# A change to a kernel

A Trainium2 kernel in Tile. Each change is traced through the code before it is run; then its result is given, and at the end why.

## The inputs

From the reference program:

~~~python
kernel_name = 'mk_gps_d4_gnn_r16_1f8160'
~~~

The reference program's inputs, by name, type and shape:

~~~text
x: float32 [3125, 256]
src: int32 [50000]
dst: int32 [50000]
edge_weight: float32 [50000]
L0_gnn_W: float32 [256, 256]
L0_gnn_att_src: float32 [4, 64]
L0_gnn_att_dst: float32 [4, 64]
L0_gnn_bias: float32 [256]
L0_gnn_gamma: float32 [256]
L0_gnn_beta: float32 [256]
L0_mix_w_qkv: float32 [256, 768]
L0_mix_b_qkv: float32 [768]
L0_mix_kln_g: float32 [32]
L0_mix_kln_b: float32 [32]
L0_mix_vln_g: float32 [32]
L0_mix_vln_b: float32 [32]
L0_mix_w1: float32 [256, 256]
L0_mix_b1: float32 [256]
L0_mix_w2: float32 [256, 256]
L0_mix_b2: float32 [256]
L0_ffn_gate_w: float32 [256, 8]
L0_ffn_gate_b: float32 [8]
L0_ffn_W1: float32 [8, 256, 512]
L0_ffn_b1: float32 [8, 512]
L0_ffn_W2: float32 [8, 512, 256]
L0_ffn_b2: float32 [8, 256]
L1_gnn_c1_w1: float32 [256, 256]
L1_gnn_c1_b1: float32 [256]
L1_gnn_c1_w2: float32 [256, 256]
L1_gnn_c1_b2: float32 [256]
L1_gnn_c1_g: float32 [256]
L1_gnn_c1_b: float32 [256]
L1_gnn_bn1_g: float32 [256]
L1_gnn_bn1_b: float32 [256]
L1_gnn_c2_w1: float32 [256, 256]
L1_gnn_c2_b1: float32 [256]
L1_gnn_c2_w2: float32 [256, 256]
L1_gnn_c2_b2: float32 [256]
L1_gnn_c2_g: float32 [256]
L1_gnn_c2_b: float32 [256]
L1_gnn_bn2_g: float32 [256]
L1_gnn_bn2_b: float32 [256]
L1_mix_W_qkv: float32 [256, 384]
L1_mix_W_out: float32 [128, 256]
L1_mix_b_out: float32 [256]
L1_ffn_Wg: float32 [256, 8]
L1_ffn_bg: float32 [8]
L1_ffn_bias: float32 [8]
L1_ffn_W1: float32 [8, 256, 512]
L1_ffn_b1: float32 [8, 512]
L1_ffn_W2: float32 [8, 512, 256]
L1_ffn_b2: float32 [8, 256]
L2_gnn_W: float32 [256, 256]
L2_gnn_att_src: float32 [8, 32]
L2_gnn_att_dst: float32 [8, 32]
L2_gnn_bias: float32 [256]
L2_gnn_gamma: float32 [256]
L2_gnn_beta: float32 [256]
L2_mix_W_qkv: float32 [256, 768]
L2_mix_b_qkv: float32 [768]
L2_mix_W_out: float32 [256, 256]
L2_mix_b_out: float32 [256]
L2_ffn_attention_mask: float32 [8, 1, 1, 256]
L2_ffn_wr: float32 [256, 1]
L2_ffn_br: float32 [1]
L2_ffn_w1: float32 [256, 1024]
L2_ffn_b1: float32 [1024]
L2_ffn_w2: float32 [1024, 256]
L2_ffn_b2: float32 [256]
L3_gnn_W1: float32 [256, 512]
L3_gnn_b1: float32 [512]
L3_gnn_W2: float32 [512, 512]
L3_gnn_b2: float32 [512]
L3_gnn_W3: float32 [512, 256]
L3_gnn_b3: float32 [256]
L3_mix_wq: float32 [256, 256]
L3_mix_wk: float32 [256, 256]
L3_mix_wv: float32 [256, 256]
L3_mix_wo: float32 [256, 256]
L3_mix_bo: float32 [256]
L3_mix_ln_k_g: float32 [64]
L3_mix_ln_k_b: float32 [64]
L3_mix_ln_v_g: float32 [64]
L3_mix_ln_v_b: float32 [64]
L3_ffn_Wr: float32 [256, 8]
L3_ffn_br: float32 [8]
L3_ffn_ln_g: float32 [8, 256]
L3_ffn_ln_b: float32 [8, 256]
L3_ffn_W1: float32 [8, 256, 1024]
L3_ffn_b1: float32 [8, 1024]
L3_ffn_W2: float32 [8, 1024, 256]
L3_ffn_b2: float32 [8, 256]
~~~

## The kernel

This version passes the check below. Parts that the changes do not touch are left out, as marked.

~~~python
import math
from contextlib import ExitStack
import concourse.bass as bass
import concourse.tile as tile
from concourse import bass_isa, mybir
from concourse._compat import with_exitstack
from concourse.masks import make_identity
F32 = mybir.dt.float32
BF16 = mybir.dt.bfloat16
I32 = mybir.dt.int32
AF = mybir.ActivationFunctionType
ALU = mybir.AluOpType
AX = mybir.AxisListType
ET = mybir.EngineType
PSUM = bass.MemoryType.PSUM
DRAM = bass.MemoryType.DRAM
P = 128
N = 3125
D = 256
NB = 25
NP = NB * P
LAST = N - (NB - 1) * P
BB = 5
E = 50000
EP, EC = 125, 400
NC = 391
NS = 416
# ... lines 28 to 33 stand in the diff
QS = NS // 4
SUPER = [(s, min(512, NP - s)) for s in range(0, NP, 512)]
IN_RANGE = "a block is how many of 24 comparisons hold: 0..24"
EXPERT_RANGE = "an expert is how many of 7 comparisons hold: 0..7"
PLACE_RANGE = "an expert's first row, and at most 24 blocks more"
def bc(ap, shape):
    idx, full = [], []
    own = list(ap.shape)
    for n in shape:
        if n is None:
            idx.append(slice(None))
            full.append(own.pop(0))
        else:
            idx.append(None)
            full.append(n)
    assert not own
    return ap[tuple(idx)].to_broadcast(full)
class Net:
    def __init__(self, ctx, tc, a, out):
# ... lines 53 to 55 left out
        self.dram = ctx.enter_context(tc.tile_pool(name="dram", bufs=1, space=DRAM))
        self.ident = c.tile([P, P], F32, name="ident")
        make_identity(nc, self.ident)
        self.cols = c.tile([P, P], F32, name="cols")
        nc.gpsimd.iota(self.cols, pattern=[[1, P]], base=0, channel_multiplier=0,
                       allow_small_or_imprecise_dtypes=True)
        self.row = c.tile([P, 1], F32, name="row")
        nc.gpsimd.iota(self.row, pattern=[[0, 1]], base=0, channel_multiplier=1,
                       allow_small_or_imprecise_dtypes=True)
        self.before = c.tile([P, P], F32, name="before")
        nc.vector.tensor_scalar(self.before, self.cols, self.row, None, op0=ALU.is_lt)
        self.earlier = c.tile([P, P], F32, name="earlier")
        nc.vector.tensor_scalar(self.earlier, self.cols, self.row, None, op0=ALU.is_gt)
        self.real = c.tile([P, 1], F32, name="real")
        nc.vector.tensor_scalar(self.real, self.row, float(LAST), None, op0=ALU.is_lt)
        self.low = c.tile([P, NE, NE], F32, name="low")
        nc.gpsimd.iota(self.low, pattern=[[1, NE], [-1, NE]], base=0, channel_multiplier=0,
                       allow_small_or_imprecise_dtypes=True)
        nc.vector.tensor_scalar(self.low, self.low, 0.0, None, op0=ALU.is_gt)
        self.first = c.tile([P, NE], F32, name="first")
        nc.gpsimd.iota(self.first, pattern=[[NP, NE]], base=1, channel_multiplier=0,
                       allow_small_or_imprecise_dtypes=True)
        self.ones = c.tile([P, P], F32, name="ones")
        nc.vector.memset(self.ones, 1.0)
        self.ones3 = c.tile([3, P], BF16, name="ones3")
# ... lines 81 to 93 stand in the diff
                              a["x"][b * P:(b + BB) * P].rearrange("(t p) f -> p t f", p=P))
    def pool(self, name, bufs, space=None, side=None):
        more = {} if space is None else dict(space=space)
        return self.tc.tile_pool(name=name, bufs=bufs, side=side, reuse_waits="tile", **more)
# ... lines 98 to 111 left out
        self.nc.sync.dma_start(t, bass.AP(tensor=w.tensor, offset=w.offset, ap=[[0, P], [1, n]]))
        return t
    def edges(self):
# ... lines 115 to 119 left out
        self.dl_rows, self.lo_rows, self.hi_rows, self.lo2_rows, self.hi2_rows = (
            self.dram.tile([NS, P], BF16, name=n) for n in ("dl_rows", "lo_rows", "hi_rows", "lo2_rows", "hi2_rows"))
        self.marks = self.rc.tile([QS, 3, 4, P], F32, name="marks")
        self.links = self.rc.tile([NE, 2, NS], F32, name="links")
# ... lines 124 to 130 stand in the diff
            flat = self.a["dst"].rearrange("p c -> (p c)")
            nc.scalar.dma_start(nxt[:EP - 1], flat[1:1 + (EP - 1) * EC].rearrange("(p c) -> p c", c=EC))
# ... lines 133 to 136 left out
            ws = p.tile([EP, EC], F32, name="ws")
# ... lines 138 to 150 left out
            nf = p.tile([EP, EC], F32, name="nf")
# ... lines 152 to 161 left out
            with tc.If(unsorted > 0):
                half = self.dram.tile([E, 4], F32, name="half")
                self.sort_by(rec, P, "low", half)
                with self.pool("again", 1) as ap:
# ... lines 166 to 172 stand in the diff
            at = 4 * (P - 1) + 1
            nc.scalar.dma_start(fl[:, 1, :NC - 1], lv[:NC - 1, at:at + 1].rearrange("c o -> o c"))
            nc.scalar.dma_start(fl[:, 1, NC - 1:], listed[E - 1:E, 1:2])
            fli = p.tile([1, 2, NC], I32, name="fli")
# ... lines 177 to 220 left out
            rows = p.tile([n, 3, 4, P], F32, name="rows")
# ... lines 222 to 246 left out
            for i in range(4):
                nc.tensor.matmul(q[:, i * n:(i + 1) * n], b[:, i:i + 1], self.ident[:n, :n], start=True, stop=True)
            nc.vector.tensor_copy(self.blk, q)
# ... lines 250 to 256 stand in the diff
            after = p.tile([n, 4, P], F32, name="after")
            nc.vector.tensor_scalar(after, dl, float(P), None, op0=ALU.is_ge)
# ... lines 259 to 309 left out
            at = p.tile([P, NB, P], F32, name="at")
# ... lines 311 to 341 left out
            after = p.tile([P, P], F32, name="after")
# ... lines 343 to 355 left out
            at = p.tile([EP, EC], F32, name="at")
# ... lines 357 to 360 left out
                place = p2.tile([EP, EC], F32, name="place")
# ... lines 362 to 392 left out
    def tok(self, q, xT, t, w, cols=slice(None), bias=None):
# ... lines 394 to 422 left out
    def feat(self, q, xT, s, n, w, f0, more=()):
# ... lines 424 to 427 left out
    def norm_group(self, p, ps, b, keep_xn=False, each=None, turn=True):
# ... lines 429 to 439 left out
    def norm_x(self, **how):
        with self.pool("ln", 2) as p, self.pool("ln_ps", 3, PSUM) as ps:
            for b in range(0, NB, BB):
                self.norm_group(p, ps, b, **how)
# ... lines 444 to 456 left out
        at = agg.rearrange("p t w -> p (t w)")[:, bass.ds(self.block_of(t, ET.DVE) * w, w)]
# ... lines 458 to 461 left out
    def gather_sum(self, pool, ps, table, w, agg, weighted=False, steps=None):
# ... lines 463 to 469 left out
                    m = pool.tile([P, n, w], F32, name="msg", bufs=7)
# ... lines 471 to 496 left out
    def source_terms(self, pool, al, H, ase, segm):
        nc, tc = self.nc, self.tc
        kk = 2 if H > 4 else 1
        nh = (NB + kk - 1) // kk
        M = nh * H
        lo, hi = ((self.lo_rows, self.hi_rows), (self.lo2_rows, self.hi2_rows))[kk - 1]
        rows = self.dram.tile([H, NS, P], F32, name=f"terms{H}")
# ... lines 504 to 506 left out
        with self.pool("st", 1) as p, self.pool("st2", 2) as p2, \
# ... lines 508 to 525 left out
            own = p.tile([P, 1], I32, name="own")
# ... lines 527 to 622 left out
            for i in range(4):
                r = p.tile([QS, P, H], F32, name="r", bufs=8 // H)
                for h in range(H):
                    nc.vector.scalar_tensor_tensor(r[:, :, h], later[:, i], ov[:, i, h:h + 1], vals[i][:, h, :],
# ... lines 627 to 633 stand in the diff
        wd = self.a[pre + "W"]
        w = pool.tile([P, 2, D + 2 * H], F32, name=pre + "W")
        nc.sync.dma_start(w[:, :, :D], wd.rearrange("(k p) f -> p k f", p=P))
        att = [self.rows(pool, pre + "att_src"), self.rows(pool, pre + "att_dst")]
        bias, gamma = self.rows(pool, pre + "bias"), self.rows(pool, pre + "gamma")
# ... lines 639 to 645 left out
        agg = pool.tile([P, NB, W], F32, name="agg")
        al = pool.tile([P, 2, NB, H], F32, name="al")
        ase = pool.tile([P, NS, H], F32, name="ase")
# ... lines 649 to 656 left out
        self.source_terms(pool, al[:, 0], H, ase, segm)
        mx = pool.tile([P, NB, H], F32, name="mx")
        for t in range(NB):
            nc.gpsimd.indirect_dma_start(out=mx[:, t, :], out_offset=None, in_=segm,
# ... lines 661 to 681 stand in the diff
        state = {}
        heads = agg[:, :, :D].rearrange("p t (h c) -> p t h c", h=H)
        with ExitStack() as own:
            steps = side(own)
# ... lines 686 to 718 left out
            def fetch(g):
                msg = msgs.tile([P, G, W], F32, name="msg")
                for j in range(G):
                    self.gather(msg[:, j, :D], htab, g * G + j)
                state["msg", g] = msg
            def scale(g):
                msg = state["msg", g]
# ... lines 726 to 732 stand in the diff
            def sums(g):
                oh, msg = state.pop(("oh", g)), state.pop(("msg", g))
# ... lines 735 to 752 left out
            for g in range(ng + 1):
# ... lines 754 to 765 left out
                if g:
# ... lines 767 to 772 stand in the diff
            nc.vector.tensor_copy(deg, agg[:, :, D + H])
        if tiny:
            nc.vector.tensor_scalar(ws, agg[:, :, D:D + H], tiny, None, op0=ALU.add)
            nc.vector.reciprocal(ws, ws)
        else:
            nc.vector.reciprocal(ws, agg[:, :, D:D + H])
# ... lines 779 to 785 stand in the diff
                    for h in range(H):
                        nc.scalar.mul(heads[:, t, h, :], heads[:, t, h, :], ws[:, t, h:h + 1])
            o = agg[:, s, :D]
# ... lines 789 to 810 left out
        nc.vector.tensor_reduce(m, v, axis=AX.X, op=ALU.add)
# ... lines 812 to 822 left out
    def through(self, pool, ps, wT, bd, w, own=False):
# ... lines 824 to 839 left out
    def key_values(self, mw, mp, ps, w, bias, gb, hc, bd, nb=BB):
        nc = self.nc
        ng = 512 // hc
# ... lines 843 to 891 left out
        s3 = sv.rearrange("p k (h c) -> p (k h) c", c=hc)
        nc.vector.tensor_tensor(s3, q[:, :D].rearrange("p (h c) -> p h c", c=hc), gvb, ALU.mult)
        nbv = mw.tile([P, hc], F32, name="nbv")
        nc.vector.tensor_scalar(nbv, bv, float(N), None, op0=ALU.mult)
# ... lines 896 to 908 left out
    def mix0(self, mw, own):
        nc, tc = self.nc, self.tc
        mp = own.enter_context(self.pool("mix2", 2))
        mz = own.enter_context(self.pool("mix1", 1))
        ps = own.enter_context(self.pool("mix_ps", 2, PSUM))
        pre = "L0_mix_"
        w = self.weight(mw, pre + "w_qkv")
        bias = self.row_of_three(mw, pre + "b_kv")
        gb = [self.plain(mw, pre + n) for n in ("kln_g", "kln_b")] + [self.rows(mw, pre + n) for n in ("vln_g", "vln_b")]
        bq, b1 = self.plain(mw, pre + "b_q"), self.plain(mw, pre + "b1")
        w1, w2 = self.weight(mw, pre + "w1"), self.weight(mw, pre + "w2")
        bd = mw.tile([P, 2, P], F32, name="bd")
        def steps():
            self.add_rows(mz, "L0_gnn_beta", "L0_mix_b2")
            wT = self.turned(mz, ps, w, 2, "wT")
            yield from self.key_values(mz, mp, ps, w, bias, gb, 32, bd)
            m = self.through(mz, ps, wT, bd, w1, own=True)
            yield
            q = ps.tile([P, 512], F32, name="mm")
            for j in range(2):
                nc.tensor.matmul(q[:, j:j + 1], bd[:, j, :], bq[:, j:j + 1], start=True, stop=True)
            t = mz.tile([P, 2], F32, name="bqd")
            nc.vector.tensor_copy(t, q[:, :2])
            q = ps.tile([P, 512], F32, name="mm")
            for f in range(2):
                for j in range(2):
                    nc.tensor.matmul(q[:, f:f + 1], w1[:, j, f * P:(f + 1) * P], t[:, j:j + 1],
                                     start=(j == 0), stop=(j == 1))
            nc.vector.tensor_tensor(b1, b1, q[:, :2], ALU.add)
            yield
            for s, n in SUPER:
                h = mp.tile([P, 2, 512], F32, name="h")
                for k in range(2):
                    q = ps.tile([P, 512], F32, name="mm")[:, :n]
                    self.feat(q, self.xT, s, n, m, k * P)
                    nc.scalar.activation(h[:, k, :n], q, AF.Gelu, bias=b1[:, k:k + 1])
                yield
                for i in range(n // P):
                    q = ps.tile([P, 512], F32, name="mm")[:, :D]
                    self.tok(q, h, i, w2)
                    self.add_x(s // P + i, q)
                    yield
        return steps()
    def mix1(self, mw, mp, ps):
        nc = self.nc
        pre = "L1_mix_"
# ... lines 955 to 1000 left out
        ps = own.enter_context(self.pool("mix_ps", 2, PSUM))
        pre = "L2_mix_"
        w, wo = self.weight(mw, pre + "W_qkv"), self.weight(mw, pre + "W_out")
        bias, bq, bv = self.row_of_three(mw, pre + "b_qkv"), self.plain(mw, pre + "b_q"), self.plain(mw, pre + "b_v")
# ... lines 1005 to 1030 left out
                s2 = mp.tile([P, 2], F32, name="s2")
# ... lines 1032 to 1111 left out
        pre = "L3_mix_"
# ... lines 1113 to 1127 left out
    def split3(self, pool, src, n, name):
        nc = self.nc
        f = n // P
        v = pool.tile([P, f], F32, name="spv")
        nc.sync.dma_start(v, src.rearrange("(p f) -> p f", p=P))
        parts = pool.tile([P, 3, f], BF16, name="sp3")
        for k in range(3):
            nc.vector.tensor_copy(parts[:, k, :], v)
            if k < 2:
                nc.vector.tensor_tensor(v, v, parts[:, k, :], ALU.subtract)
# ... lines 1138 to 1150 stand in the diff
        if affine is not None:
            lg, lb = (self.plain(p, pre + n) for n in affine)
        head = whole.enter_context(ExitStack())
# ... lines 1154 to 1170 stand in the diff
                xg = r.tile([P, 2, P], F32, name="xg", bufs=4)
                self.to_T(ps, xn[:, i, :], xg)
# ... lines 1173 to 1200 left out
            at = r.tile([P, BB, 2], F32, name="at")
            last = r.tile([P, BB], F32, name="last")
            nc.vector.tensor_reduce(last, pos, axis=AX.X, op=ALU.max)
            both = r.tile([P, BB], F32, name="both")
# ... lines 1205 to 1212 stand in the diff
            nc.vector.tensor_tensor(c, c, pos, ALU.subtract)
            nc.vector.tensor_reduce(cw[:, b:b + BB, 0], c, axis=AX.X, op=ALU.add)
            for i in range(BB):
                n = LAST if b + i == NB - 1 else P
                for k in range(2):
# ... lines 1218 to 1237 stand in the diff
            nf = r1.tile([P, NE], F32, name="nf")
            nc.vector.tensor_copy(nf, ni)
            zero = r1.tile([P, NE], F32, name="zero")
            nc.vector.memset(zero, 0.0)
# ... lines 1242 to 1257 stand in the diff
            ex = r1.tile([1, ES], F32, name="exf")
            nc.vector.memset(ex, 0.0)
            st0 = r1.tile([1, ES], F32, name="st0")
            nc.vector.memset(st0, 0.0)
            for e in range(1, NE):
                s = st[0:1, e:e + 1]
                nc.vector.scalar_tensor_tensor(ex, sl, s, ex, op0=ALU.is_ge, op1=ALU.add)
                t = r.tile([1, ES], F32, name="stt")
# ... lines 1266 to 1271 stand in the diff
            rows_at = p.tile([1, ES], I32, name="rows_at")
            nc.vector.scalar_tensor_tensor(rows_at, ex, float(NP), sl, op0=ALU.mult, op1=ALU.add)
            head.close()
            lp = whole.enter_context(self.pool("mo2", 1, side="right"))
            b2 = lp.tile([3, NE * D], BF16, name="b2")
            nc.sync.dma_start(b2, b2d)
            with self.pool("sl3", 3) as s3, self.pool("sl2", 2) as s2, \
                    self.pool("pt", 1, PSUM) as pt, \
                    self.pool("ph", 2, PSUM) as ph:
                state = {}
                def load(t):
                    at = nc.values_load(rows_at[0:1, t:t + 1], engines=(ET.SP,), min_val=0,
                                        max_val=NE * NP - P, skip_runtime_bounds_check_because=PLACE_RANGE)
# ... lines 1285 to 1294 stand in the diff
                    xe = s2.tile([P, 2, P], F32, name="xe")
                    if affine is None:
                        nc.vector.tensor_copy(xe, q)
                    else:
# ... lines 1299 to 1328 stand in the diff
                    e = d["e"]
                    q = ph.tile([P, D], F32, name="y")
                    nc.tensor.matmul(q, self.ones3, b2[:, bass.ds(e * D, D)], start=True, stop=False)
# ... lines 1332 to 1359 stand in the diff
        m = pool.tile([P, nb], F32, name="m")
        nc.vector.tensor_reduce(m, lg, axis=AX.X, op=ALU.max)
# ... lines 1362 to 1368 left out
        nc.vector.tensor_reduce(s, e, axis=AX.X, op=ALU.add)
        if guard:
            none = pool.tile([P, nb], F32, name="none")
# ... lines 1372 to 1375 left out
    def top2(self, pool, once, v):
        nc, nb, n = self.nc, v.shape[1], v.shape[2]
        other, own = bc(v, [None, None, n, None]), bc(v, [None, None, None, n])
# ... lines 1379 to 1384 left out
        sel = pool.tile([P, nb, n], F32, name="sel")
        nc.vector.tensor_reduce(sel, gt, axis=AX.X, op=ALU.add)
# ... lines 1387 to 1403 stand in the diff
        mv = pool.tile([P, 2, 2], F32, name=name + "mv")
        for k in range(2):
# ... lines 1406 to 1419 left out
        pre = f"L1_gnn_c{i}_"
        w1, w2 = self.weight(pool, pre + "w1"), self.weight(pool, pre + "w2")
        b1, b2 = self.three_of(pool, pre + "b1"), self.plain(pool, pre + "b2")
        g, be = self.plain(pool, pre + "g"), self.plain(pool, pre + "b")
        tab = self.dram.tile([NP, D], F32, name=pre + "tab")
        agg = pool.tile([P, NB, D], F32, name="agg")
# ... lines 1426 to 1433 left out
        self.gather_sum(pool, ps, tab, D, agg, weighted=True, steps=steps)
# ... lines 1435 to 1456 left out
            hT = gw.tile([P, 2, NP], F32, name="hT")
# ... lines 1458 to 1476 left out
    def ffn(self, *args, **more):
        with ExitStack() as whole:
            route, rest = self.mixture(whole, *args, **more)
            for b in range(0, NB, BB):
# ... lines 1481 to 1487 stand in the diff
        with self.pool("mix", 1) as mw:
            with self.pool("gnn", 1) as gw, self.pool("gnn2", 2) as gp:
                self.gat(Pools(gw, gp, GAT_ONE), "L2_gnn_", 8, 0.0, lambda own: self.mix2(mw, own))
    def ffn2(self):
        nc, tc = self.nc, self.tc
# ... lines 1493 to 1498 stand in the diff
            xn_all = p.tile([P, NB, D], F32, name="xn_all")
            wt = p.tile([P, NB], F32, name="wt")
            wr, br = self.rows(p, pre + "wr"), self.rows(p, pre + "br")
            def each(lp, ps, b, xn):
                nc.scalar.copy(xn_all[:, b:b + BB, :], xn)
                for i in range(BB):
# ... lines 1505 to 1514 left out
            ids = p.tile([P, NB], I32, name="ids")
            back = p.tile([P, NB], I32, name="backs")
            cw = p.tile([P, NB], F32, name="cw")
            with self.pool("rk", 1) as r, self.pool("rk2", 2) as r2, \
# ... lines 1519 to 1528 left out
                base = r.tile([P, 1], I32, name="base")
# ... lines 1530 to 1543 left out
                    ge = r2.tile([P, nd, NB], F32, name="ge")
# ... lines 1545 to 1585 left out
                at = r.tile([P, NB], F32, name="at")
# ... lines 1587 to 1589 left out
                nc.gpsimd.iota(node, pattern=[[P, NB]], base=KS * P, channel_multiplier=1,
                               allow_small_or_imprecise_dtypes=True)
                nc.vector.tensor_tensor(place, place, node, ALU.subtract)
                nc.vector.tensor_tensor(place, place, sel, ALU.mult)
                nc.vector.tensor_tensor(place, place, node, ALU.add)
# ... lines 1595 to 1601 stand in the diff
                tc.add_to_no_dep_group(pre, s.ins)
            with self.pool("ks", 1) as k1, self.pool("ks2", 2) as k2, \
                    self.pool("ks_ps", 2, PSUM) as ps:
                xs = k1.tile([P, KS, D], F32, name="xs")
                sT = k1.tile([P, 2, KS * P], F32, name="sT")
# ... lines 1607 to 1613 stand in the diff
                    n = min(4, KS - t0)
                    h = k2.tile([P, 8, 512], F32, name="h")
                    for c in range(8):
                        q = ps.tile([P, 512], F32, name="h")[:, :n * P]
                        self.feat(q, sT, t0 * P, n * P, w1, c * P)
                        nc.scalar.activation(h[:, c, :n * P], q, AF.Gelu_apprx_tanh, bias=b1[:, c:c + 1])
                    y = k2.tile([P, 4, D], F32, name="y")
                    for i in range(n):
# ... lines 1622 to 1633 stand in the diff
    def gcn3(self):
        nc, tc = self.nc, self.tc
        with self.pool("gnn", 1) as gw, self.pool("gnn2", 2) as gp:
# ... lines 1637 to 1643 left out
            agg = gw.tile([P, NB, 512], F32, name="agg")
# ... lines 1645 to 1695 left out
    def layer3(self):
# ... lines 1697 to 1703 stand in the diff
        o = self.out
# ... lines 1705 to 1711 stand in the diff
        self.long, self.short, self.names = long, short, names
    def tile(self, shape, dtype, name, **more):
        long = name in self.names or name.startswith("L")
        return (self.long if long else self.short).tile(shape, dtype, name=name, **more)
@with_exitstack
def tile_gps(ctx: ExitStack, tc: tile.TileContext, a: dict, out: bass.AP):
    net = Net(ctx, tc, a, out)
# ... lines 1719 to 1726 stand in the diff
            net.xT = xp.tile([P, 2, NP], F32, name="xT")
            net.layer3()
    net.xT = None
    net.ffn3()
    net.store()
def laid_out(inputs):
# ... lines 1733 to 1759 left out
    a["L3_mix_wqkv"] = np.concatenate([a.pop("L3_mix_" + n).T for n in ("wq", "wk", "wv")], axis=1)
    a["L3_mix_wo"] = a["L3_mix_wo"].T
# ... lines 1762 to 1767 stand in the diff
def kernel(**inputs):
# ... lines 1769 to 1774 left out
    for name, v in laid_out(inputs).items():
        arrays[f"in_{name}"] = v
        args[name] = nc.dram_tensor(f"in_{name}", v.shape, _mybir.dt.from_np(v.dtype), kind="ExternalInput").ap()
# ... lines 1778 to 1782 left out
~~~

## The check

Each version is built for the chip and then run in the instruction-level simulator with its race detector on. The run must end, and the outputs must be finite and agree with the reference within bounds. A version can fail by a data race, a semaphore race, a deadlock, NaN or inf, wrong values, a read of memory that it has not written, or a refusal by the build. The simulator fills memory that was never written with NaN and refuses most reads of bytes that still belong to an earlier tile. Tile gives a tile its slot at its first write; tiles of one tag take their slots in the order in which the code first writes them, while other ready work may be reordered; a deadlock over slots is found when the kernel is built.

## Change 1, to the kernel above

~~~diff
--- before.py
+++ after.py
@@ -28,6 +28,8 @@
 G = 4
 NE = 8
 ES = 56
+DX = D + 4
+MARK = 32768
 EPS = 1e-5
 FAR = 1e6
 LOW = -1e30
@@ -81,13 +83,11 @@
         nc.vector.memset(self.ones3, 1.0)
         self.eps = c.tile([P, 1], F32, name="eps")
         nc.vector.memset(self.eps, EPS)
-        self.sent = self.dram.tile([NE * NP, D], F32, name="sent")
-        self.back = self.dram.tile([ES * P, D], F32, name="back")
-        with self.pool("zeros", 1) as zp:
-            zeros = zp.tile([P, 8 * D], F32, name="zeros")
-            nc.gpsimd.memset(zeros, 0.0)
-            for r in range(0, NE * NP, 8 * P):
-                nc.scalar.dma_start(self.sent[r:r + 8 * P].rearrange("(p k) f -> p (k f)", p=P), zeros)
+        self.sent = self.dram.tile([NE * NP, DX], F32, name="sent")
+        self.back = self.dram.tile([2 * NP + NE * NP + 32 * P, D], F32, name="back")
+        self.goes = c.tile([P, NB, 2], F32, name="goes")
+        nc.gpsimd.iota(self.goes, pattern=[[P, NB], [NP, 2]], base=0, channel_multiplier=1,
+                       allow_small_or_imprecise_dtypes=True)
         self.x = c.tile([P, NB, D], F32, name="x")
         for b in range(0, NB, BB):
             nc.sync.dma_start(self.x[:, b:b + BB, :],
@@ -124,7 +124,7 @@
         self.last = self.rc.tile([P, NB], I32, name="last")
         self.none = self.rc.tile([P, NB], F32, name="none")
         listed = self.dram.tile([NC * P, 4], F32, name="listed")
-        with self.pool("edge", 1) as p:
+        with self.pool("edge", 1, side="right") as p:
             dst = p.tile([EP, EC], I32, name="dst")
             nc.sync.dma_start(dst, self.a["dst"])
             nxt = p.tile([EP, EC], I32, name="nxt")
@@ -166,7 +166,7 @@
                     rec2 = ap.tile([EP, EC, 4], F32, name="rec2")
                     nc.sync.dma_start(rec2, half.rearrange("(p c) f -> p c f", c=EC))
                     self.sort_by(rec2, NB, "high", listed)
-        with self.pool("slot", 1) as p, self.pool("slot_ps", 1, PSUM) as ps:
+        with self.pool("slot", 1, side="right") as p, self.pool("slot_ps", 1, PSUM) as ps:
             fl = p.tile([1, 2, NC], F32, name="fl")
             lv = listed.rearrange("(c e) f -> c (e f)", e=P)
             nc.sync.dma_start(fl[:, 0, :], lv[:, 1:2].rearrange("c o -> o c"))
@@ -250,7 +250,7 @@
             self.runs(rows[:, 1], b)
     def runs(self, dl, b):
         nc, tc, n = self.nc, self.tc, QS
-        with self.pool("run", 1) as p, self.pool("run_ps", 1, PSUM) as ps:
+        with self.pool("run", 1, side="right") as p, self.pool("run_ps", 1, PSUM) as ps:
             reset, pen, later = (self.marks[:, i] for i in range(3))
             before = p.tile([n, 4, P], F32, name="before")
             nc.vector.tensor_scalar(before, dl, 0.0, None, op0=ALU.is_lt)
@@ -627,7 +627,7 @@
                                                    op0=ALU.add, op1=ALU.max)
                 nc.sync.dma_start(segm[i * QS * P:(i + 1) * QS * P].rearrange("(t e) h -> t (e h)", e=P),
                                   r.rearrange("t e h -> t (e h)"))
-    def gat(self, pool, pre, H, tiny, side, deg=None, after=None):
+    def gat(self, pool, pre, H, tiny, side, deg=None, after=None, during=None):
         nc, tc = self.nc, self.tc
         C = D // H
         W = D + H + (deg is not None)
@@ -661,21 +661,24 @@
                                          in_offset=bass.IndirectOffsetOnAxis(ap=self.last[:, t:t + 1], axis=0))
         nc.vector.tensor_tensor(mx, mx, bc(self.none, [None, None, H]), ALU.add)
         nc.vector.tensor_tensor(mx, mx, al[:, 0], ALU.max)
-        dm = pool.tile([P, NB, 2, H], F32, name="dm")
+        dm3 = pool.tile([P, NB, 2, H, 3], BF16, name="dm3")
+        ws = pool.tile([P, NB, H], F32, name="ws")
+        once = ExitStack()
+        op = once.enter_context(self.pool("once", 1))
+        dm = op.tile([P, NB, 2, H], F32, name="dm")
         nc.vector.tensor_copy(dm[:, :, 0, :], al[:, 1])
         nc.vector.tensor_tensor(mx, mx, al[:, 1], ALU.add)
         nc.vector.scalar_tensor_tensor(dm[:, :, 1, :], mx, 0.2, mx, op0=ALU.mult, op1=ALU.max)
-        dm3 = pool.tile([P, NB, 2, H, 3], BF16, name="dm3")
-        left = pool.tile([P, NB, 2, H], F32, name="left")
+        left = op.tile([P, NB, 2, H], F32, name="left")
         for i in range(3):
             v = left if i else dm
             nc.vector.tensor_copy(dm3[..., i], v)
             if i < 2:
                 nc.vector.tensor_tensor(left, v, dm3[..., i], ALU.subtract)
-        ws = pool.tile([P, NB, H], F32, name="ws")
         nc.vector.tensor_tensor(ws, al[:, 0], al[:, 1], ALU.add)
         nc.vector.scalar_tensor_tensor(ws, ws, 0.2, ws, op0=ALU.mult, op1=ALU.max)
         nc.vector.tensor_tensor(ws, ws, dm[:, :, 1, :], ALU.subtract)
+        once.close()
         dmf = dm3.rearrange("p t s h k -> p (t s h k)")
         Z = 2
         ng = NS // G
@@ -726,7 +729,7 @@
                 al_ = state["w", g // Z][:, (g % Z) * G:(g % Z + 1) * G, :]
                 mh = msg[:, :, :D].rearrange("p j (h c) -> p j h c", h=H)
                 nc.vector.tensor_tensor(mh, mh, bc(al_, [None, None, None, C]), ALU.mult)
-                nc.scalar.copy(msg[:, :, D:D + H], al_)
+                nc.vector.tensor_copy(msg[:, :, D:D + H], al_)
                 if deg is not None:
                     nc.vector.memset(msg[:, :, D + H:], 1.0)
                 state["oh", g] = self.one_hot(pool, g)
@@ -767,6 +770,8 @@
                     self.add_group(agg, g - 1, state.pop(("q", g - 1)))
                 if g % 6:
                     next(steps, None)
+                if g < ng and during is not None:
+                    during(g)
             for _ in steps:
                 pass
         if deg is not None:
@@ -779,7 +784,7 @@
         then = after() if after is not None else None
         for b in range(0, NB, BB):
             s = slice(b, b + BB)
-            if H > 4:
+            if H > 4 or b < 2 * BB:
                 nc.vector.tensor_tensor(heads[:, s], heads[:, s], bc(ws[:, s], [None, None, None, C]), ALU.mult)
             else:
                 for t in range(b, b + BB):
@@ -1138,13 +1143,13 @@
         out = self.dram.tile([3, n], BF16, name=name)
         nc.sync.dma_start(out.rearrange("k (p f) -> p k f", p=P), parts)
         return out
-    def mixture(self, whole, pre, names, kind, gate, gate_b, H, act, twice=False, affine=None):
+    def mixture(self, whole, mark, pre, names, kind, gate, gate_b, H, act, twice=False, affine=None):
         nc, tc, a = self.nc, self.tc, self.a
         w1n, b1n, w2n, b2n = (pre + n for n in names)
         nh, nq = H // P, H // 512
+        mark *= MARK
         p = whole.enter_context(self.pool("mo", 1, side="right"))
         ids = p.tile([P, NB, 2], I32, name="ids")
-        idf = p.tile([P, NB, 2], F32, name="idf")
         cw = p.tile([P, NB, 2], F32, name="cw")
         run = p.tile([P, NE], F32, name="run")
         nc.vector.memset(run, 0.0)
@@ -1154,17 +1159,17 @@
         r1 = head.enter_context(self.pool("ro", 1, side="right"))
         r = head.enter_context(self.pool("ro2", 2, side="right"))
         ps = head.enter_context(self.pool("ro_ps", 2, PSUM))
-        xs = r1.tile([P, NB, D], F32, name="xs")
+        xs = r1.tile([P, NB, DX], F32, name="xs")
+        nc.vector.tensor_copy(xs[:, :, D:D + 2], self.goes)
         wg = self.weight(r1, gate)
         bg = self.rows(r1, gate_b[0])
         for nm in gate_b[1:]:
             nc.vector.tensor_add(bg, bg, self.rows(r1, nm))
-        b1 = self.split3(r, a[b1n].rearrange("e h -> (e h)"), NE * H, pre + "b1_3")
         b2d = self.split3(r, a[b2n].rearrange("e h -> (e h)"), NE * D, pre + "b2_3")
         def route(b):
             mv, rs = self.stats(r, lambda i: self.x[:, b + i, :], BB, "ln")
             q = ps.tile([P, BB, NE], F32, name="lg", bufs=1)
-            rows = xs[:, b:b + BB, :]
+            rows = xs[:, b:b + BB, :D]
             xn = r.tile([P, BB, D], F32, name="xn") if twice else rows
             for i in range(BB):
                 self.normed(xn[:, i, :], self.x[:, b + i, :], mv, rs, i)
@@ -1205,8 +1210,8 @@
             nc.vector.tensor_reduce(both, pos, axis=AX.X, op=ALU.add)
             nc.vector.tensor_tensor(at[:, :, 0], both, last, ALU.subtract)
             nc.vector.tensor_copy(at[:, :, 1], last)
-            nc.vector.tensor_scalar(idf[:, b:b + BB, :], at, -1.0, None, op0=ALU.add)
-            nc.vector.tensor_copy(ids[:, b:b + BB, :], idf[:, b:b + BB, :])
+            nc.vector.tensor_scalar(ids[:, b:b + BB, :], at, -1.0, None, op0=ALU.add)
+            nc.vector.tensor_scalar(xs[:, b:b + BB, D + 2:], at, float(mark), None, op0=ALU.add)
             nc.vector.tensor_tensor(pos, pos, bc(last, [None, None, NE]), ALU.is_equal)
             nc.vector.tensor_tensor(pos, pos, c, ALU.mult)
             nc.vector.tensor_reduce(cw[:, b:b + BB, 1], pos, axis=AX.X, op=ALU.add)
@@ -1218,20 +1223,18 @@
                     s = nc.gpsimd.indirect_dma_start(
                         out=self.sent,
                         out_offset=bass.IndirectOffsetOnAxis(ap=ids[:n, b + i, k:k + 1], axis=0),
-                        in_=rows[:n, i, :], in_offset=None)
+                        in_=xs[:n, b + i, :], in_offset=None)
                     if b + i + k:
                         tc.declare_no_dep(s.ins, group=pre, reason="every row has a place of its own")
                     tc.add_to_no_dep_group(pre, s.ins)
         def rest():
             wp = whole.enter_context(self.pool("ew", 1))
-            w1 = wp.tile([P, NE, 2 * H], F32, name="w1")
             w2 = wp.tile([P, NE, nh * D], F32, name="w2")
             for e in range(NE):
-                nc.sync.dma_start(w1[:, e, :].rearrange("p (k f) -> p k f", k=2),
-                                  a[w1n][e].rearrange("(k p) f -> p k f", p=P))
                 nc.sync.dma_start(w2[:, e, :].rearrange("p (k f) -> p k f", k=nh),
                                   a[w2n][e].rearrange("(k p) f -> p k f", p=P))
-            w1f, w2f = w1.rearrange("p e f -> p (e f)"), w2.rearrange("p e f -> p (e f)")
+            w2f = w2.rearrange("p e f -> p (e f)")
+            w1d = a[w1n].rearrange("e d f -> (e d) f")
             ni = r1.tile([P, NE], I32, name="ni")
             nc.vector.tensor_scalar(ni, run, 127.0, None, op0=ALU.add)
             nc.vector.tensor_scalar(ni, ni, 7, None, op0=ALU.logical_shift_right)
@@ -1242,16 +1245,6 @@
             st = r1.tile([P, NE], F32, name="st")
             nc.vector.tensor_tensor_scan(st, nf, zero, 0.0, ALU.add, ALU.add)
             nc.vector.tensor_sub(st, st, nf)
-            step = r1.tile([P, NE - 1], F32, name="step")
-            nc.vector.tensor_scalar(step, nf[:, :NE - 1], float(P), float(NP), op0=ALU.mult, op1=ALU.subtract)
-            back_at = r1.tile([P, NB, 2], F32, name="back_at")
-            nc.vector.tensor_copy(back_at, idf)
-            for e in range(1, NE):
-                t = r.tile([P, NB, 2], F32, name="ge")
-                nc.vector.tensor_scalar(t, idf, float(e * NP), step[:, e - 1:e], op0=ALU.is_ge, op1=ALU.mult)
-                nc.vector.tensor_tensor(back_at, back_at, t, ALU.add)
-            backi = p.tile([P, NB, 2], I32, name="backi")
-            nc.vector.tensor_copy(backi, back_at)
             sl = r1.tile([1, ES], F32, name="sl")
             nc.gpsimd.iota(sl, pattern=[[1, ES]], base=0, channel_multiplier=0,
                            allow_small_or_imprecise_dtypes=True)
@@ -1266,6 +1259,14 @@
                 nc.vector.tensor_scalar(t, sl, s, s, op0=ALU.is_ge, op1=ALU.mult)
                 nc.vector.tensor_tensor(st0, st0, t, ALU.max)
             nc.vector.tensor_sub(sl, sl, st0)
+            place = r1.tile([1, ES], F32, name="place")
+            nc.vector.tensor_scalar(place, sl, float(P), None, op0=ALU.mult)
+            nc.vector.scalar_tensor_tensor(place, ex, float(NP), place, op0=ALU.mult, op1=ALU.add)
+            q = ps.tile([P, ES], F32, name="own", bufs=1)
+            nc.tensor.matmul(q, self.ones[0:1, :], place, start=True, stop=True)
+            own, void = (p.tile([P, ES], F32, name=n) for n in ("own", "void"))
+            nc.vector.tensor_scalar(own, q, self.row, float(1 + mark), op0=ALU.add, op1=ALU.add)
+            nc.vector.tensor_scalar(void, q, self.row, float(2 * NP), op0=ALU.add, op1=ALU.add)
             nc.vector.tensor_scalar(sl, sl, float(NB - 1), float(P), op0=ALU.min, op1=ALU.mult)
             exi = p.tile([1, ES], I32, name="exi")
             nc.vector.tensor_copy(exi, ex)
@@ -1285,10 +1286,12 @@
                     more = (ET.DVE,) if affine is not None else ()
                     e = nc.values_load(exi[0:1, t:t + 1], engines=(ET.PE, ET.SP) + more, min_val=0,
                                        max_val=NE - 1, skip_runtime_bounds_check_because=EXPERT_RANGE)
-                    xr = s3.tile([P, D], F32, name="xr")
+                    xr = s3.tile([P, DX], F32, name="xr", bufs=5)
                     nc.sync.dma_start(xr, self.sent[bass.ds(at, P), :])
-                    br = s3.tile([3, H], BF16, name="br")
-                    nc.sync.dma_start(br, b1[:, bass.ds(e * H, H)])
+                    w1 = s3.tile([P, 2, H], F32, name="w1", bufs=4)
+                    nc.sync.dma_start(w1, w1d[bass.ds(e * D, D), :].rearrange("(k p) f -> p k f", p=P))
+                    br = s3.tile([P, nh], F32, name="br", bufs=4)
+                    nc.sync.dma_start(br, a[b1n][bass.ds(e * P, P), :])
                     q = pt.tile([P, 2, P], F32, name="tx")
                     for k in range(2):
                         nc.tensor.transpose(q[:, k, :], xr[:, k * P:(k + 1) * P], self.ident)
@@ -1299,30 +1302,26 @@
                         for k in range(2):
                             nc.vector.tensor_scalar(xe[:, k, :], q[:, k, :], lg[:, bass.ds(e * 2 + k, 1)],
                                                     lb[:, bass.ds(e * 2 + k, 1)], op0=ALU.mult, op1=ALU.add)
-                    state[t] = dict(e=e, br=br, xe=xe)
+                    o, v = own[:, t:t + 1], void[:, t:t + 1]
+                    to = s3.tile([P, 2], F32, name="to")
+                    nc.vector.tensor_scalar(to, xr[:, D:D + 2], v, None, op0=ALU.subtract)
+                    nc.vector.scalar_tensor_tensor(to, xr[:, D + 2:], o, to, op0=ALU.is_equal, op1=ALU.mult)
+                    toi = s3.tile([P, 1], I32, name="toi", bufs=5)
+                    nc.vector.scalar_tensor_tensor(toi, to[:, 0:1], v, to[:, 1:2], op0=ALU.add, op1=ALU.add)
+                    state[t] = dict(e=e, w1=w1, br=br, xe=xe, to=toi)
                 def first(t):
                     d = state[t]
-                    e = d["e"]
-                    h = s2.tile([P, H], F32, name="h")
+                    hT = s2.tile([P, nh, P], F32, name="hT", bufs=3)
                     for j in range(nq):
-                        q = ph.tile([P, 512], F32, name="h")
-                        nc.tensor.matmul(q, self.ones3, d["br"][:, j * 512:(j + 1) * 512], start=True, stop=False)
-                        for k in range(2):
-                            nc.tensor.matmul(q, d["xe"][:, k, :], w1f[:, bass.ds(e * (2 * H) + (k * H + j * 512), 512)],
-                                             start=False, stop=(k == 1))
-                        nc.scalar.activation(h[:, j * 512:(j + 1) * 512], q, act)
-                    d["h"] = h
-                def turn(t):
-                    d = state[t]
-                    hT = s2.tile([P, nh, P], F32, name="hT")
-                    for j in range(nq):
-                        q = ph.tile([P, 4, P], F32, name="th")
-                        for c in range(4):
-                            nc.tensor.transpose(q[:, c, :], d["h"][:, (4 * j + c) * P:(4 * j + c + 1) * P], self.ident)
-                        if j % 2:
-                            nc.scalar.copy(hT[:, 4 * j:4 * j + 4, :], q)
-                        else:
-                            nc.vector.tensor_copy(hT[:, 4 * j:4 * j + 4, :], q)
+                        q = ph.tile([P, 4, P], F32, name="h", bufs=3)
+                        for i in range(4):
+                            c = 4 * j + i
+                            for k in range(2):
+                                nc.tensor.matmul(q[:, i, :], d["w1"][:, k, c * P:(c + 1) * P],
+                                                 d["xe"][:, k, :], start=(k == 0), stop=(k == 1))
+                        for i in range(4):
+                            c = 4 * j + i
+                            nc.scalar.activation(hT[:, c, :], q[:, i, :], act, bias=d["br"][:, c:c + 1])
                     d["hT"] = hT
                 def second(t):
                     d = state.pop(t)
@@ -1332,28 +1331,36 @@
                     for c in range(nh):
                         nc.tensor.matmul(q, d["hT"][:, c, :], w2f[:, bass.ds(e * (nh * D) + c * D, D)],
                                          start=False, stop=(c == nh - 1))
-                    y = s2.tile([P, D], F32, name="y")
+                    y = s2.tile([P, D], F32, name="y", bufs=3)
                     nc.vector.tensor_copy(y, q)
-                    nc.sync.dma_start(self.back[t * P:(t + 1) * P, :], y)
-                for t in range(ES + 3):
+                    s = nc.gpsimd.indirect_dma_start(
+                        out=self.back, out_offset=bass.IndirectOffsetOnAxis(ap=d["to"][:, 0:1], axis=0),
+                        in_=y, in_offset=None)
+                    if t:
+                        tc.declare_no_dep(s.ins, group=pre + "y", reason="every place has a row of its own")
+                    tc.add_to_no_dep_group(pre + "y", s.ins)
+                for t in range(ES + 2):
                     if t < ES:
                         load(t)
                     if 0 <= t - 1 < ES:
                         first(t - 1)
                     if 0 <= t - 2 < ES:
-                        turn(t - 2)
-                    if 0 <= t - 3 < ES:
-                        second(t - 3)
-            with self.pool("co", 8, side="right") as g:
-                for t in range(NB):
-                    n = LAST if t == NB - 1 else P
-                    for k in range(2):
-                        y = g.tile([P, D], F32, name="yb")
-                        nc.gpsimd.indirect_dma_start(
-                            out=y[:n], out_offset=None, in_=self.back,
-                            in_offset=bass.IndirectOffsetOnAxis(ap=backi[:n, t, k:k + 1], axis=0))
-                        nc.vector.scalar_tensor_tensor(self.x[:n, t, :], y[:n], cw[:n, t, k:k + 1], self.x[:n, t, :],
-                                                       op0=ALU.mult, op1=ALU.add)
+                        second(t - 2)
+            back = self.back[:2 * NP].rearrange("(k t p) f -> p t k f", k=2, p=P)
+            with self.pool("co", 3) as g:
+                for b in range(0, NB, BB):
+                    y = g.tile([P, BB, 2, D], F32, name="yb")
+                    whole_ones = BB if b + BB < NB else BB - 1
+                    for k, eng in ((0, nc.sync), (1, nc.scalar)):
+                        eng.dma_start(y[:, :whole_ones, k, :], back[:, b:b + whole_ones, k, :])
+                        if whole_ones < BB:
+                            eng.dma_start(y[:LAST, BB - 1, k, :], back[:LAST, NB - 1, k, :])
+                    for i in range(BB):
+                        t = b + i
+                        n = LAST if t == NB - 1 else P
+                        for k in range(2):
+                            nc.vector.scalar_tensor_tensor(self.x[:n, t, :], y[:n, i, k, :], cw[:n, t, k:k + 1],
+                                                           self.x[:n, t, :], op0=ALU.mult, op1=ALU.add)
         return route, rest
     def exps(self, pool, lg):
         nc, nb, n = self.nc, lg.shape[1], lg.shape[2]
@@ -1387,17 +1394,24 @@
         nc.vector.tensor_scalar(sel, sel, 2.0, None, op0=ALU.is_lt)
         return sel
     def layer0(self):
-        self.norm_x(keep_xn=True)
         with ExitStack() as whole:
             rest = []
             def after():
-                route, r = self.mixture(whole, "L0_ffn_", ("W1", "b1", "W2", "b2"), "plain", "L0_ffn_gate_w",
+                route, r = self.mixture(whole, 0, "L0_ffn_", ("W1", "b1", "W2", "b2"), "plain", "L0_ffn_gate_w",
                                         ["L0_ffn_gate_b"], 512, AF.Gelu)
                 rest.append(r)
                 return route
             with self.pool("mix", 1) as mw, self.pool("gnn", 1) as gw, self.pool("gnn2", 2) as gp:
-                self.gat(Pools(gw, gp, GAT_ONE), "L0_gnn_", 4, 1e-16, lambda own: self.mix0(mw, own), deg=self.deg,
-                         after=after)
+                pool = Pools(gw, gp, GAT_ONE)
+                zeros = pool.tile([P, DX], F32, name="zeros")
+                self.nc.vector.memset(zeros, 0.0)
+                def empty(g):
+                    if g % 4 == 0 and g // 4 < NB:
+                        r = g // 4 * 8 * P
+                        self.nc.sync.dma_start(self.sent[r:r + 8 * P].rearrange("(p k) f -> p k f", p=P),
+                                               bc(zeros, [None, 8, None]))
+                self.gat(pool, "L0_gnn_", 4, 1e-16, lambda own: self.mix0(mw, own), deg=self.deg, after=after,
+                         during=empty)
             rest[0]()
     def batch_norm(self, pool, h, g, b, name):
         nc = self.nc
@@ -1481,7 +1495,7 @@
                 route(b)
             rest()
     def ffn1(self):
-        self.ffn("L1_ffn_", ("W1", "b1", "W2", "b2"), "chosen", "L1_ffn_Wg", ["L1_ffn_bg", "L1_ffn_bias"], 512, AF.Relu)
+        self.ffn(1, "L1_ffn_", ("W1", "b1", "W2", "b2"), "chosen", "L1_ffn_Wg", ["L1_ffn_bg", "L1_ffn_bias"], 512, AF.Relu)
     def layer2(self):
         nc, tc = self.nc, self.tc
         self.norm_x()
@@ -1493,6 +1507,8 @@
         keep = N // 2 - 1
         KS = -(-keep // P)
         pre = "L2_ffn_"
+        done = self.dram.tile([KS * P, D], F32, name="done")
+        kept = self.dram.tile([(KS + NB) * P, D], F32, name="kept")
         with self.pool("kept", 1) as p:
             w1, w2 = self.weight(p, pre + "w1"), self.weight(p, pre + "w2")
             b1, b2 = self.plain(p, pre + "b1"), self.three_of(p, pre + "b2")
@@ -1595,7 +1611,7 @@
                 nc.vector.tensor_copy(ids, place)
             for t in range(NB):
                 s = nc.gpsimd.indirect_dma_start(
-                    out=self.sent, out_offset=bass.IndirectOffsetOnAxis(ap=ids[:, t:t + 1], axis=0),
+                    out=kept, out_offset=bass.IndirectOffsetOnAxis(ap=ids[:, t:t + 1], axis=0),
                     in_=xn_all[:, t, :], in_offset=None)
                 if t:
                     tc.declare_no_dep(s.ins, group=pre, reason="every row has a place of its own")
@@ -1607,7 +1623,7 @@
                 for t0 in range(0, KS, 4):
                     n = min(4, KS - t0)
                     nc.sync.dma_start(xs[:, t0:t0 + n, :],
-                                      self.sent[t0 * P:(t0 + n) * P].rearrange("(t p) f -> p t f", p=P))
+                                      kept[t0 * P:(t0 + n) * P].rearrange("(t p) f -> p t f", p=P))
                     for t in range(t0, t0 + n):
                         self.to_T(ps, xs[:, t, :], sT[:, :, t * P:(t + 1) * P])
                 for t0 in range(0, KS, 4):
@@ -1622,12 +1638,12 @@
                         q = ps.tile([P, D], F32, name="y")
                         self.tok(q, h, i, w2, bias=b2)
                         nc.vector.tensor_copy(y[:, i, :], q)
-                    nc.sync.dma_start(self.back[t0 * P:(t0 + n) * P].rearrange("(t p) f -> p t f", p=P), y[:, :n, :])
+                    nc.sync.dma_start(done[t0 * P:(t0 + n) * P].rearrange("(t p) f -> p t f", p=P), y[:, :n, :])
             with self.pool("co", 8) as g:
                 for t in range(NB):
                     y = g.tile([P, D], F32, name="yb")
                     nc.gpsimd.indirect_dma_start(
-                        out=y, out_offset=None, in_=self.back,
+                        out=y, out_offset=None, in_=done,
                         in_offset=bass.IndirectOffsetOnAxis(ap=back[:, t:t + 1], axis=0))
                     nc.vector.scalar_tensor_tensor(self.x[:, t, :], y, cw[:, t:t + 1], self.x[:, t, :],
                                                    op0=ALU.mult, op1=ALU.add)
@@ -1697,7 +1713,7 @@
         nc, tc = self.nc, self.tc
         self.gcn3()
     def ffn3(self):
-        self.ffn("L3_ffn_", ("W1", "b1", "W2", "b2"), "again", "L3_ffn_Wr", ["L3_ffn_br"], 1024, AF.Gelu, twice=True,
+        self.ffn(2, "L3_ffn_", ("W1", "b1", "W2", "b2"), "again", "L3_ffn_Wr", ["L3_ffn_br"], 1024, AF.Gelu, twice=True,
                  affine=("ln_g", "ln_b"))
     def store(self):
         nc = self.nc
@@ -1705,7 +1721,7 @@
         for b in range(0, NB - 1, 6):
             nc.sync.dma_start(o[b * P:(b + 6) * P].rearrange("(t p) f -> p t f", p=P), self.x[:, b:b + 6, :])
         nc.sync.dma_start(o[(NB - 1) * P:N], self.x[:LAST, NB - 1, :])
-GAT_ONE = ("agg", "al", "mx", "ase", "dm", "dm3", "left", "ws")
+GAT_ONE = ("agg", "al", "mx", "ase", "dm3", "ws", "zeros")
 CONV_ONE = ("agg",)
 class Pools:
     def __init__(self, long, short, names):
@@ -1719,8 +1735,9 @@
     net.deg = net.c.tile([P, NB], F32, name="deg")
     with net.pool("edges", 1) as net.ec:
         with net.pool("runs", 1) as net.rc, net.pool("xT", 1) as xp:
+            net.xT = xp.tile([P, 2, NP], F32, name="xT")
+            net.norm_x(keep_xn=True)
             net.edges()
-            net.xT = xp.tile([P, 2, NP], F32, name="xT")
             for f in (net.layer0, net.layer1, net.ffn1, net.layer2, net.ffn2):
                 f()
         with net.pool("xT", 1) as xp:
@@ -1762,6 +1779,9 @@
     for n in ("br", "b2"):
         a["L2_ffn_" + n] = a["L2_ffn_" + n].reshape(1, -1)
     a["L2_ffn_wr"] = a["L2_ffn_wr"].reshape(1, D)
+    for l in (0, 1, 3):
+        b = a[f"L{l}_ffn_b1"]
+        a[f"L{l}_ffn_b1"] = b.reshape(NE, -1, P).transpose(0, 2, 1).reshape(NE * P, -1)
     for n in ("L2_ffn_b1", "L3_ffn_ln_g", "L3_ffn_ln_b"):
         a[n] = parts(a[n])
     return {n: np.ascontiguousarray(v) for n, v in a.items()}
~~~

### Trace

1. Hunks in order.
- Constants DX = 260 and MARK = 32768.
- `sent` becomes [25600, 260] and `back` [36096, 256]; the zero fill is removed; `goes` [P, 25, 2] is added.
- The pools "edge", "slot" and "run" move to the right side.
- `gat` gains `during`; `dm` and `left` go to a short pool "once"; one copy moves from ScalarE to VectorE; the scaling branch changes.
- `mixture`: `idf`, `backi`, the resident `w1` and the b1 split go. Rows gain 4 columns, and `own`, `void`, per-slot `w1`/`br` and a scatter by `toi` arrive. `turn` is gone, and the final gather is plain DMAs.
- `layer0`: `norm_x` leaves, and `empty` zeroes `sent`.
- `ffn2`: scatter and read move from `sent` to new `kept`, and results from `back` to new `done`.
- The top level moves `xT` and `norm_x` before `edges`; `laid_out` reorders b1.

2. Is all of `sent` zeroed before layer 0 reads it? ng = 416/4 = 104. `empty(g)` acts at g = 0, 4, ..., 96 with r = 0, 1024, ..., 24576. The last trip ends at 25600 = NE * NP. The source broadcast is [P, 8, 260] and the destination "(p k) f -> p k f" has the same shape. `zeros` is in GAT_ONE, so it is a single long tile, and the memset precedes the DMAs through the tracked tile. The scatter declares independence only within group `pre`, which the zero DMAs never join, so the fill stays ordered ahead.

3. Do the marks identify real rows? A place is ids = at - 1, and the stored mark is at + mark. For slot t and partition p, `own` = place + p + 1 + mark, equal exactly when the row was sent in this mixture. Values of at lie in 1..25600, below 32768, so marks 0, 32768 and 65536 do not overlap; zeros miss because own >= 1. All values are exact in fp32. `goes` holds 128t + p and 3200 more for k = 1, matching "(k t p) f" of the read-back. One column matches, so `toi` = (goes - void) + void.

4. Can void rows collide or overrun? There are at least 49 used blocks. For trailing slots ex = 7, and uncapped sl is at most 55 - 49 + 25 = 31. The largest void is 6400 + 22400 + 3968 + 127 = 32895, below 36096. With sl > 24 the read is capped to block 24, but `place` was taken before the `min`, so old marks there cannot match. Destinations are unique within a DMA, which the Trainium skill's DMA page requires of a scatter.

5. New operands of the routing tail. The `own` matmul takes lhsT [1, 128] and rhs [1, 56] into 224 bytes of one bank; VectorE then reads PSUM with one pointer and one immediate scalar, a single PSUM tensor input. Other tags of `ro_ps` are partly left out, so its total cannot be formed. `place` is written before the matmul.

6. New expert loop. `w1[:, k, c*P:(c+1)*P]` against `xe[:, k, :]` gives 128 hidden rows by 128 tokens. Four groups share one bank but run one after another: group i=1's start clears bits, while group 0 has already stopped and its data stays, as the PSUM page of the Trainium skill describes. PSUM tags are tx 1, h 3, y 2: 6 banks. The bias row e*P + p, column c, is b1[e, cP + p], which the transpose in `laid_out` gives.

7. Slots in that loop. xe(0) is written in trip 0 and last read by first(0) in trip 1; xe(2) is written in trip 2, two slots suffice. hT(t) is used one trip later, with three slots. toi(t) is used at trip t+2, with five slots. On trip 57 only second(55) runs. For H = 1024, streamed w1 takes 4 * 8 KiB = 32 KiB against 64 KiB removed; no cycle appears.

8. Read-back. For b = 20, four whole blocks are read and then `y[:LAST]` with LAST = 53; the arithmetic uses `:n` too. Every real token has two destinations, so unfilled `back` rows for the 75 padding tokens are not read. Scatters other than the first drop only ordering inside their group.

9. `gat`: does anything printed read `dm` or `left` after `once.close()`? The last printed reader is the `ws` subtraction before it; `dmf` comes from `dm3`. The order of stack closing is consistent. Moving `norm_x` places its xT write after the allocation of `xT`, still before layer 0. `x` was loaded by the constructor.

10. `ffn2`: who writes `kept`? The only writer is
`out=kept, out_offset=...ids[:, t:t + 1]`.
Its name is new, so no unchanged line can fill it. Numbers: keep = 3125//2 - 1 = 1561 and KS = 13, so KS * P = 1664. `place` becomes (place - node) * sel + node, with `node` starting at base KS * P = 1664. Selected tokens therefore use their rank place, and unselected ones, padding included, go to rows 1664..4863. The rank computation is left out, but `keep` and KS = ceil(keep/128) fix the intended ranks at 0..1560.

11. Who reads it? For t0 = 0, rows 0..511 are all written. For t0 = 4 and 8, rows up to 1535 are written. For t0 = 12, n = 1, the read is `kept[1536:1664]`. Rows 1561..1663, 103 rows, have no writer. Before the change this range lay in `sent`, which the constructor zeroed and earlier mixtures partly overwrote, so it was defined. The removed fill and the renamed buffer together leave it undefined. No memset of `xs` or `kept` is printed between allocation and read.

12. Is the tail perhaps harmless? The DMA copies all 128 rows to `xs[:, 12, :]`, and `self.to_T(ps, xs[:, t, :], ...)` sends them through TensorE. No row limit such as `:n` on partitions appears, so undefined rows enter the expert whatever later gather ignores them.

13. `done` for comparison: y is computed for all 13 blocks and written for rows 0..1663, so its coverage is complete; only its contents inherit the undefined tail.

14. Weighing. The routing redesign holds on the printed lines, its riskiest part being the void destinations. The shortfall in `kept` is certain on every schedule, since no write exists to be ordered. It is expected to be met as a read of never-written DRAM in layer 2's feed-forward; the NaN fill would be its later symptom. The forecast is failure by an unwritten read.

Verdict before the run: it reads memory that it has not written, or goes out of bounds (chance of passing: 6 in 100).

### Result

The version produced NaN or inf.

~~~text
NonfiniteError: kept_42049 has 26368 nan elements, 80.46875%
~~~

## Trying a fix

Step 11 found it: `kept` rows 1561..1663 have no writer. Those 103 rows of D = 256 are the message's 26368 NaN elements, and 103 of the 128 rows read at t0 = 12 is its 80.46875%. The repair must read only written rows and define the rest of `xs`.

~~~diff
--- before.py
+++ after.py
@@ -1621,8 +1621,12 @@
                 xs = k1.tile([P, KS, D], F32, name="xs")
                 sT = k1.tile([P, 2, KS * P], F32, name="sT")
+                nc.vector.memset(xs[:, KS - 1, :], 0.0)
+                nc.sync.dma_start(xs[:keep - (KS - 1) * P, KS - 1, :], kept[(KS - 1) * P:keep])
                 for t0 in range(0, KS, 4):
                     n = min(4, KS - t0)
-                    nc.sync.dma_start(xs[:, t0:t0 + n, :],
-                                      kept[t0 * P:(t0 + n) * P].rearrange("(t p) f -> p t f", p=P))
+                    m = min(n, KS - 1 - t0)
+                    if m > 0:
+                        nc.sync.dma_start(xs[:, t0:t0 + m, :],
+                                          kept[t0 * P:(t0 + m) * P].rearrange("(t p) f -> p t f", p=P))
                     for t in range(t0, t0 + n):
                         self.to_T(ps, xs[:, t, :], sT[:, :, t * P:(t + 1) * P])
~~~

Blocks 0..11 are read whole; block 12 takes 25 rows over a zeroed `xs[:, 12, :]`, so nothing unwritten is read and no space is added. Tile orders the memset before the DMA on the same bytes. The remaining risk is hidden behind this stop: `done` has only 1664 rows while the computation of its gather index `back` is left out, and the widened mixture of layer 3 has not yet run. Both look likely to hold. Chance of passing: 82 in 100.

The patched version passed the check.

The run confirms that the unwritten tail was the only stop: the widened layer 3 mixture and the gather from `done` also passed, in the simulator only, as the patched version was not run on a chip. It cures the fault, giving up no part of the change. Zeroing rows 1561..1663 of `kept` before the scatters would also do, since the whole-block read would then meet only written rows. The forecast on `back` guessed at left-out lines.

## Why change 1 failed

The deciding rule is the checker's: memory never written holds NaN, and no ordering can supply a write that does not exist. Before the change `self.sent` was protected by the constructor's zero fill. The change moves that fill into layer 0's `empty`, which still fills `self.sent` but never touches `kept`.

On a chip (not run) those rows would hold whatever DRAM had. Whether a nonfinite leftover would reach real tokens depends on the left-out `to_T` and the index code for `back`, so harm is unclear.

The trace in hindsight. The forecast was right about the cause and the place, though the result is classed as NaN or inf and not as an unwritten read. Steps 10 and 11 decided it: one writer, then a last read that goes past the rows it fills. One sentence of step 11 is false: it blames the removed fill and the renamed buffer together, but the new buffer alone leaves the rows unwritten. The constructor's fill reached only `sent`, and step 2 had shown that `empty` still zeroes all of `sent`. Step 14 expected NaN as a "later symptom"; the message already reports it in `kept` itself. Step 10 inferred places 0..1560 with the rank computation left out; the NaN count supports 1561 filled rows, and the patched version's read of `kept` up to `keep` passed. Step 12 relied on the unseen body of `to_T`; the runs do not settle what it does with a NaN tail. The routing redesign of steps 3 to 8, left open by the early stop, is supported by the patched version passing with it unchanged, in the simulator only.

To carry over. When a change gives a scatter a fresh buffer or removes a zero fill, count the rows the scatter really fills against the rows later loads read, rounded up to whole blocks of 128.
